# A change to a kernel

A Trainium2 kernel in Tile for eight cores. Each change is traced through the code before it is run; then its result is given, and at the end why.

## The inputs

From the reference program:

~~~python
kernel_name = 'mk_macaron_d1_jaxref_r8_9120e1'
_drawn_inputs = setup_float32
def setup_float32(seed: int=0):
    np.random.seed(seed)
    _w = jnp.asarray
    def _L0_attn_setup():
        import jax, jax.numpy as jnp
        import numpy as np
        import math
        NUM_HEADS = 16
        ROPE_BASE = 10000.0
        def _rope_cos_sin(seq_len, head_dim, dtype):
            half = head_dim // 2
            inv_freq = 1.0 / ROPE_BASE ** (jnp.arange(0, head_dim, 2, dtype=jnp.float32) / head_dim)
            t = jnp.arange(seq_len, dtype=jnp.float32)
            freqs = jnp.einsum('i,j->ij', t, inv_freq)
            cos = jnp.cos(freqs).astype(dtype)[None, None]
            sin = jnp.sin(freqs).astype(dtype)[None, None]
            return (cos, sin)
        def _apply_rope(x, cos, sin):
            half = x.shape[-1] // 2
            x1, x2 = (x[..., :half], x[..., half:])
            return jnp.concatenate([x1 * cos - x2 * sin, x2 * cos + x1 * sin], axis=-1)
        key = jax.random.key(0)
        ks = jax.random.split(key, 5)
        B, S, H = (2, 256, 256)
        scale = 1.0 / math.sqrt(H)
        return {'hidden_states': jax.random.normal(ks[0], (B, S, H), dtype=jnp.float32), 'Wq': jax.random.normal(ks[1], (H, H), dtype=jnp.float32) * scale, 'Wk': jax.random.normal(ks[2], (H, H), dtype=jnp.float32) * scale, 'Wv': jax.random.normal(ks[3], (H, H), dtype=jnp.float32) * scale, 'Wo': jax.random.normal(ks[4], (H, H), dtype=jnp.float32) * scale}
    _L0_attn_in = _L0_attn_setup()
    def _L0_ffn_setup():
        import jax, jax.numpy as jnp
        import numpy as np
        B, S, D = (2, 128, 256)
        E, F, TOP_K = (8, 176, 2)
        key = jax.random.key(0)
        k1, k2, k3, k4, k5 = jax.random.split(key, 5)
        scale = 0.02
        return {'hidden_states': jax.random.normal(k1, (B, S, D), jnp.float32), 'gate_w': jax.random.normal(k2, (E, D), jnp.float32) * scale, 'w_gate': jax.random.normal(k3, (E, D, F), jnp.float32) * scale, 'w_up': jax.random.normal(k4, (E, D, F), jnp.float32) * scale, 'w_down': jax.random.normal(k5, (E, F, D), jnp.float32) * scale}
    _L0_ffn_in = _L0_ffn_setup()
    _d = {'L0_attn_hidden_states': _L0_attn_in['hidden_states'], 'L0_attn_Wq': _L0_attn_in['Wq'], 'L0_attn_Wk': _L0_attn_in['Wk'], 'L0_attn_Wv': _L0_attn_in['Wv'], 'L0_attn_Wo': _L0_attn_in['Wo'], 'L0_ffn_gate_w': _L0_ffn_in['gate_w'], 'L0_ffn_w_gate': _L0_ffn_in['w_gate'], 'L0_ffn_w_up': _L0_ffn_in['w_up'], 'L0_ffn_w_down': _L0_ffn_in['w_down']}
    _x0 = _d['L0_attn_hidden_states']
    _d['L0_attn_hidden_states'] = jax.random.normal(jax.random.fold_in(jax.random.key(0), 1), (4, 1024, 256), dtype=_x0.dtype)
    del _x0
    return _d
def setup_float32(seed=0):
    import zlib
    import numpy as np
    out = dict(_drawn_inputs(seed))
    spreads = {}
    factors = {'L0_ffn_gate_w': 6.682,
     'L0_ffn_w_gate': 5.861,
     'L0_ffn_w_up': 5.803,
     'L0_ffn_w_down': 5.792}
    for name, (base, spread) in spreads.items():
        noise = np.random.default_rng([zlib.crc32(name.encode()), seed]).standard_normal(out[name].shape)
        drawn = base * np.exp(spread * noise) if base else spread * noise
        out[name] = jnp.asarray(drawn.astype(out[name].dtype))
    for name, factor in factors.items():
        out[name] = (out[name] * factor).astype(out[name].dtype)
    return out
def setup_inputs():
    return {k: jnp.asarray(v).astype(jnp.bfloat16) for k, v in setup_float32(0).items()}
~~~

## The kernel

This version passes the check below.

~~~python
import numpy as np
import concourse.bass as bass
from concourse import mybir
from concourse.libnrt import (
    PhysicalAddress,
    get_dma_mask_from_physical,
    logical_to_physical_core_id,
)
F32, BF16, F16 = mybir.dt.float32, mybir.dt.bfloat16, mybir.dt.float16
AF = mybir.ActivationFunctionType
ALU = mybir.AluOpType
AX = mybir.AxisListType
NODE = 128
P = 128
D = 256
E = 8
FF = 176
J = 11
HSC = 2.0**-6
def input_shard_spec():
    return {"L0_attn_hidden_states": (("core_a", "core_b"), None, None)}
def _tables():
    inv = 1.0 / 10000.0 ** (np.arange(0, 16, 2, dtype=np.float32) / np.float32(16))
    t = (2 * np.arange(512)[None, :] + np.arange(2)[:, None]).astype(np.float32)
    dim = np.arange(P) % 16
    ang = t[:, None, :] * inv[dim % 8].astype(np.float32)[None, :, None]
    sgn = np.where(dim < 8, -1.0, 1.0)[None, :, None]
    cs = np.stack([np.cos(ang), np.sin(ang) * sgn], 2)
    cs = cs.reshape(2, P, 2, 2, 256).transpose(0, 1, 3, 2, 4)
    return np.ascontiguousarray(cs.reshape(2, P, 1024)).astype(np.float16)
def _consts():
    k = np.arange(P)[:, None]
    q = np.arange(P)[None, :]
    out = np.zeros((2, P, 132), np.float32)
    out[0, :, :128] = k < q
    out[1, :, :128] = k <= q
    par = (np.arange(P) // 16) % 2
    out[:, :, 128] = par == 0
    out[:, :, 129] = par == 1
    return out
def kernel(tc, ins, outs):
    nc = tc.nc
    out = outs[0]
    x_d = ins["L0_attn_hidden_states"]
    cs_d = nc.inline_tensor(_tables(), name="rope_cs")
    cn_d = nc.inline_tensor(_consts(), name="diag_consts")
    pid = nc.sync.partition_id()
    par = pid % 2
    with (
        tc.sbuf_pool(name="per", bufs=1) as per,
        tc.sbuf_pool(name="tmp", bufs=3) as tmp,
        tc.sbuf_pool(name="ptp", bufs=4) as ptp,
        tc.psum_pool(name="pS", bufs=2) as pS,
        tc.psum_pool(name="pV", bufs=1) as pV,
        tc.psum_pool(name="pG", bufs=2) as pG,
        tc.psum_pool(name="pM", bufs=1) as pM,
    ):
        def T(shape, dt, name):
            return per.tile(shape, dt, name=name)
        xs = T([P, 4, D], BF16, "xs")
        xv = x_d.rearrange("b (s p two) d -> two p (b s) d", p=P, two=2)
        nc.sync.dma_start(out=xs[:], in_=xv[bass.ds(par, 1), :, :, :].rearrange("o p s d -> (o p) s d"))
        gw = T([E, D], BF16, "gw")
        nc.scalar.dma_start(out=gw[:], in_=ins["L0_ffn_gate_w"][:, :])
        wgl = T([P, E, 2, FF], BF16, "wgl")
        wul = T([P, E, 2, FF], BF16, "wul")
        nc.scalar.dma_start(out=wgl[:], in_=ins["L0_ffn_w_gate"].rearrange("e (p k) f -> p e k f", k=2))
        nc.sync.dma_start(out=wul[:], in_=ins["L0_ffn_w_up"].rearrange("e (p k) f -> p e k f", k=2))
        wd = T([P, J, D], BF16, "wd")
        nc.sync.dma_start(out=wd[:], in_=ins["L0_ffn_w_down"].rearrange("e f d -> (e f) d").rearrange("(p j) d -> p j d", j=J))
        wraw = T([P, 4, 2, D], BF16, "wraw")
        for i, n in enumerate(("Wq", "Wk", "Wv", "Wo")):
            nc.scalar.dma_start(out=wraw[:, i, :, :], in_=ins["L0_attn_" + n].rearrange("(a p) h -> p a h", p=P))
        cs = T([P, 2, 512], F16, "cs")
        nc.sync.dma_start(out=cs[:], in_=cs_d[bass.ds(par, 1), :, :].rearrange("o p (a c) -> (o p) a c", a=2))
        cn = T([P, 132], F32, "cn")
        nc.sync.dma_start(out=cn[:], in_=cn_d[bass.ds(par, 1), :, :].rearrange("o p c -> (o p) c"))
        wg = T([P, 2, E, FF], BF16, "wg")
        wu = T([P, 2, E, FF], BF16, "wu")
        for k in range(2):
            nc.vector.tensor_copy(wg[:, k, :, :], wgl[:, :, k, :])
        for k in range(2):
            nc.vector.tensor_copy(wu[:, k, :, :], wul[:, :, k, :])
        idf = T([P, P], F32, "idf")
        nc.gpsimd.memset(idf[:], 0.0)
        nc.gpsimd.affine_select(idf[:], idf[:], pattern=[[-1, P]], compare_op=ALU.not_equal, fill=1.0, base=0, channel_multiplier=1)
        idh = T([P, P], F16, "idh")
        nc.vector.tensor_copy(idh[:], idf[:])
        idb = T([P, P], BF16, "idb")
        nc.vector.tensor_copy(idb[:], idf[:])
        ones2 = T([P, 2, 32], BF16, "ones2")
        nc.gpsimd.memset(ones2[:], 0.0)
        nc.gpsimd.memset(ones2[:, 0, 0:16], 1.0)
        nc.gpsimd.memset(ones2[:, 1, 16:32], 1.0)
        mhalf = T([P, 2], F32, "mhalf")
        nc.gpsimd.memset(mhalf[:], -0.5)
        mone = T([P, 2], F32, "mone")
        nc.gpsimd.memset(mone[:], -1.0)
        kvo = [T([P, 1536], F16, f"kvo{i}") for i in range(2)]
        kvt = [T([P, 1536], F16, f"kvt{i}") for i in range(2)]
        for i in range(2):
            nc.gpsimd.memset(kvo[i][:, 512:], 0.0)
        recv = T([P, 2, 8, 512], BF16, "recv")
        maskT = T([P, P], BF16, "maskT")
        nc.vector.tensor_copy(maskT[:], cn[:, 0:128])
        wT = T([P, 4, 2, D], BF16, "wT")
        wR = T([P, 2, 2, D], BF16, "wR")
        for i in range(4):
            for kh in range(2):
                pt = pM.tile([P, D], BF16, name="pm")
                for a in range(2):
                    nc.tensor.transpose(pt[:, a * P:(a + 1) * P], (wraw[:, i, a, kh:D:2] if i < 3 else wraw[:, i, a, kh * P:(kh + 1) * P]), idb[:])
                nc.vector.tensor_copy(wT[:, i, kh, :], pt[:])
                if i < 2:
                    src = wT[:, i, kh, :].rearrange("p (h two d) -> p h two d", two=2, d=8)
                    dst = wR[:, i, kh, :].rearrange("p (h two d) -> p h two d", two=2, d=8)
                    for t in range(2):
                        nc.scalar.copy(dst[:, :, t, :], src[:, :, 1 - t, :])
        gT = T([P, 2, E], BF16, "gT")
        pt = pM.tile([P, 2, E], BF16, name="pm")
        for k in range(2):
            nc.tensor.transpose(pt[:, k, :], gw[:, k:D:2], idb[:E, :E])
        nc.vector.tensor_copy(gT[:], pt[:])
        def lnorm_T(src, name):
            mv = tmp.tile([P, 2, 2], F32, name="mv")
            for s in range(2):
                st = tmp.tile([P, 6], F32, name="st")
                nc.vector.bn_stats(st[:], src[:, s, :])
                nc.vector.bn_aggr(mv[:, s, :], st[:])
            ve = tmp.tile([P, 2], F32, name="ve")
            nc.gpsimd.tensor_scalar(ve[:], mv[:, :, 1], 1e-5, None, ALU.add)
            rs = tmp.tile([P, 2], F32, name="rs")
            nc.gpsimd.tensor_tensor(rs[:], ve[:], mhalf[:], ALU.pow)
            z = tmp.tile([P, 2, D], F16, name="z")
            pt = pM.tile([P, 2, 256], F16, name="pm")
            for s in range(2):
                nc.vector.tensor_scalar(z[:, s, :], src[:, s, :], mv[:, s, 0:1], rs[:, s:s + 1], ALU.subtract, ALU.mult)
                for k in range(2):
                    nc.tensor.transpose(pt[:, k, s * P:(s + 1) * P], z[:, s, k:D:2], idh[:])
            zT = tmp.tile([P, 2, 256], F16, name=name)
            nc.scalar.copy(zT[:], pt[:])
            return zT
        def ffn(src, dst):
            zT = lnorm_T(src, "zT")
            lp = pM.tile([P, 2, E], F32, name="pm")
            for s in range(2):
                for k in range(2):
                    nc.tensor.matmul(lp[:, s, :], zT[:, k, s * P:(s + 1) * P], gT[:, k, :], start=k == 0, stop=k == 1)
            lg = tmp.tile([P, 2, E], F32, name="lg")
            nc.vector.tensor_copy(lg[:], lp[:])
            mx = tmp.tile([P, 2, 8], F32, name="mx")
            dl = tmp.tile([P, 2, E], F32, name="dl")
            for s in range(2):
                nc.vector.max(mx[:, s, :], lg[:, s, :])
                nc.vector.tensor_scalar(dl[:, s, :], lg[:, s, :], mx[:, s, 0:1], None, ALU.subtract)
            ex = tmp.tile([P, 2, E], F32, name="ex")
            nc.scalar.activation(ex[:], dl[:], AF.Exp)
            em = tmp.tile([P, 2, E], F32, name="em")
            sm = tmp.tile([P, 2], F32, name="sm")
            wp = pM.tile([P, 256], F32, name="pm")
            for s in range(2):
                nc.vector.scalar_tensor_tensor(em[:, s, :], lg[:, s, :], mx[:, s, 1:2], ex[:, s, :], ALU.is_ge, ALU.mult, accum_out=sm[:, s:s + 1])
                wrep = tmp.tile([P, E, 16], F16, name="wrep")
                rsm = tmp.tile([P, 1], F32, name="rsm")
                nc.gpsimd.tensor_tensor(rsm[:], sm[:, s:s + 1], mone[:, 0:1], ALU.pow)
                nc.vector.tensor_scalar(wrep[:], em[:, s, :, None].broadcast_to([P, E, 16]), rsm[:], None, ALU.mult)
                nc.tensor.matmul(wp[:, s * P:(s + 1) * P], wrep[:].rearrange("p e c -> p (e c)"), idh[:], start=True, stop=True)
            wb = tmp.tile([P, 256], F16, name="wb")
            nc.scalar.copy(wb[:], wp[:])
            h = tmp.tile([P, J, 256], F16, name="h", bufs=2)
            for j in range(J):
                gu = pG.tile([P, 512], F32, name="gu")
                for i, w in enumerate((wg, wu)):
                    for k in range(2):
                        nc.tensor.matmul(gu[:, i * 256:(i + 1) * 256], w[:, k, :, :].rearrange("p e f -> p (e f)").rearrange("p (c j) -> p j c", j=J)[:, j, :], zT[:, k, :], start=k == 0, stop=k == 1)
                t = tmp.tile([P, 256], F32, name="th")
                nc.scalar.activation(t[:], gu[:, :256], AF.Tanh, scale=0.5)
                a = tmp.tile([P, 256], F32, name="aa")
                nc.vector.scalar_tensor_tensor(a[:], t[:], 1.0, gu[:, :256], ALU.add, ALU.mult)
                b = tmp.tile([P, 256], F16, name="bb")
                nc.vector.scalar_tensor_tensor(b[:], a[:], HSC, gu[:, 256:], ALU.mult, ALU.mult)
                nc.gpsimd.tensor_tensor(h[:, j, :], b[:], wb[:], ALU.mult)
            dp = pM.tile([P, 2, D], F32, name="pm")
            for s in range(2):
                for j in range(J):
                    nc.tensor.matmul(dp[:, s, :], h[:, j, s * P:(s + 1) * P], wd[:, j, :], start=j == 0, stop=j == J - 1)
            nc.vector.scalar_tensor_tensor(dst, dp[:], 0.25 / HSC, src, ALU.mult, ALU.add)
        x1 = [T([P, 2, D], F32, f"x1_{i}") for i in range(2)]
        x2 = [T([P, 2, D], F32, f"x2_{i}") for i in range(2)]
        yb = [T([P, 2, D], BF16, f"yb_{i}") for i in range(2)]
        qz = [T([P, 2, 2, 256], F16, f"qz_{i}") for i in range(2)]
        ctxT = [T([P, 2, 256], F16, f"ctx_{i}") for i in range(2)]
        def rope(which, zT, hh, dst):
            qp = pS.tile([P, 2, 512], F32, name="st")
            for m in range(2):
                for i, w in enumerate((wT, wR)):
                    for k in range(2):
                        nc.tensor.matmul(qp[:, m, i * 256:(i + 1) * 256], w[:, which, k, m * P:(m + 1) * P], zT[:, k, :], start=k == 0, stop=k == 1)
            ab = tmp.tile([P, 2, 512], F16, name="ab")
            nc.vector.tensor_tensor(ab[:], qp[:], cs[:, hh, None, :].broadcast_to([P, 2, 512]), ALU.mult)
            nc.vector.tensor_tensor(dst, ab[:, :, :256], ab[:, :, 256:], ALU.add)
        def qkv(hh):
            zT = lnorm_T(x1[hh], "z2T")
            rope(1, zT, hh, kvo[hh][:, :512].rearrange("p (m c) -> p m c", m=2))
            vp = pM.tile([P, 2, D], F32, name="pm")
            for s in range(2):
                for k in range(2):
                    nc.tensor.matmul(vp[:, s, :], zT[:, k, s * P:(s + 1) * P], wT[:, 2, k, :], start=k == 0, stop=k == 1)
            vo = kvo[hh][:, 512:].rearrange("p (g c) -> p g c", c=64)
            vi = vp[:].rearrange("p s (r c) -> p (s r) c", c=32)
            for e in range(2):
                nc.scalar.copy(vo[:, :, e * 48:e * 48 + 16], vi[:, :, e * 16:e * 16 + 16])
            qf = tmp.tile([P, 2, 256], F16, name="qf")
            rope(0, zT, hh, qf[:])
            for e in range(2):
                nc.vector.tensor_scalar(qz[hh][:, :, e, :], qf[:], cn[:, 128 + e:129 + e], None, ALU.mult)
        def kT(kv, m, g, kb):
            off = m * 256 + (kb % 2) * P
            return kv[kb // 2][32 * g:32 * g + 32, off:off + P]
        def vS(kv, kb, h):
            off = 512 + (kb % 2) * 512 + h * 32
            return kv[kb // 2][:, off:off + 32]
        def attention(qh):
            units = []
            for kb in range(2 * qh + 1):
                units += [(kvo, kb, "own"), (kvt, kb, "oth")]
            units.append((None, 2 * qh + 1, "both"))
            for m in range(2):
                pv = pV.tile([P, 2, 256], F32, name="pv")
                first = True
                for ui, (kv, kb, kind) in enumerate(units):
                    last = ui == len(units) - 1
                    sp = ptp.tile([P, 4, 512], BF16, name="sp")
                    for pp in range(2):
                        st = pS.tile([P, 2, 512], F32, name="st")
                        for e in range(2):
                            for o in range(2 if kind == "both" else 1):
                                for b in range(2):
                                    g = 2 * pp + b
                                    if kind == "both":
                                        c0, w, kvx, q0 = e * 256 + o * P, P, (kvo, kvt)[o], P
                                    else:
                                        c0, w, kvx, q0 = e * 256, 256, kv, 0
                                    nc.tensor.matmul(st[:, b, c0:c0 + w], kT(kvx, m, g, kb), qz[qh][32 * g:32 * g + 32, m, e, q0:], start=True, stop=True)
                        nc.scalar.activation(sp[:, 2 * pp:2 * pp + 2, :], st[:], AF.Exp, scale=0.25)
                        dv = sp[:, 2 * pp:2 * pp + 2, :].rearrange("p b (e c) -> p (b e) c", e=2)
                        if kind == "both" or (kb == 2 * qh and kind == "own"):
                            nc.gpsimd.affine_select(dv[:, :, :P], dv[:, :, :P], pattern=[[0, 4], [1, P]], compare_op=ALU.is_ge,
                                                    fill=0.0, base=0, channel_multiplier=-1)
                        if kind == "both" or (kb == 2 * qh and kind == "oth"):
                            o = P if kind == "both" else 0
                            nc.vector.tensor_tensor(dv[:, :, o:o + P], dv[:, :, o:o + P], maskT[:, None, :].broadcast_to([P, 4, P]), ALU.mult)
                    for e in range(2):
                        for o in range(2 if kind == "both" else 1):
                            if kind == "both":
                                c0, w, kvx, q0 = e * 256 + o * P, P, (kvo, kvt)[o], P
                            else:
                                c0, w, kvx, q0 = e * 256, 256, kv, 0
                            fin = last and e == 1 and o == 1
                            for t in range(2):
                                for g in range(4):
                                    lhs = vS(kvx, kb, m * 8 + 2 * g + e) if t == 0 else ones2[:, e, :]
                                    nc.tensor.matmul(pv[32 * g:32 * g + 32, t, q0:], lhs, sp[:, g, c0:c0 + w],
                                                     start=first and t == 0, stop=fin, skip_group_check=True)
                            first = False
                rden = tmp.tile([P, 256], F32, name="rden")
                nc.vector.reciprocal(rden[:], pv[:, 1, :])
                nc.vector.tensor_tensor(ctxT[qh][:, m, :], pv[:, 0, :], rden[:], ALU.mult)
        def outproj(qh):
            op = pM.tile([P, 2, D], F32, name="pm")
            for s in range(2):
                for m in range(2):
                    nc.tensor.matmul(op[:, s, :], ctxT[qh][:, m, s * P:(s + 1) * P], wT[:, 3, m, :], start=m == 0, stop=m == 1)
            nc.vector.tensor_tensor(x2[qh][:], op[:], x1[qh][:], ALU.add)
        phys = [[logical_to_physical_core_id(l, n, trn_type="TRN2") for l in range(NODE)] for n in range(2)]
        with tc.collective(
            replica_groups=[list(range(8))], sems=4, shared_outs=[kvt[0][:], kvt[1][:], recv[:]]
        ) as cc:
            def exchange(hh):
                for arm in tc.SwitchCoreId([mybir.EngineType.Pool], n=4 * NODE):
                    ph = phys[arm.node_id_4 & 1]
                    me = ph.index(arm.pa.phys)
                    dst = ph[me ^ 1]
                    pa = PhysicalAddress.from_phys(dst)
                    cc.remote_dma(kvt[hh][:], kvo[hh][:], remote_sem=cc.sems[hh], pid=pa.pnc, routing_id=pa.rid,
                                  dma_engine_mask=get_dma_mask_from_physical(arm.pa.phys, dst))
                cc.wait_inc(cc.sems[hh], 16, acquire=[kvt[hh][:]])
            def send_out(hh):
                for arm in tc.SwitchCoreId([mybir.EngineType.Pool], n=4 * NODE):
                    ph = phys[arm.node_id_4 & 1]
                    me = ph.index(arm.pa.phys)
                    r, base = me % 8, me - me % 8
                    dst = ph[base]
                    pa = PhysicalAddress.from_phys(dst)
                    if r:
                        cc.remote_dma(recv[:, hh, r, :], yb[hh][:].rearrange("p s d -> p (s d)"), remote_sem=cc.sems[2 + hh],
                                      pid=pa.pnc, routing_id=pa.rid, dma_engine_mask=get_dma_mask_from_physical(arm.pa.phys, dst))
                    else:
                        total = sum(bin(get_dma_mask_from_physical(ph[base + q], dst)).count("1") for q in range(1, 8))
                        cc.wait_inc(cc.sems[2 + hh], total, acquire=[recv[:]])
                ov = out.rearrange("b (s p two) d -> b two p s d", p=P, two=2)
                with tc.If(pid == 0):
                    for r in range(8):
                        src = yb[hh][:] if r == 0 else recv[:, hh, r, :].rearrange("p (s d) -> p s d", s=2)
                        nc.sync.dma_start(out=ov[r // 2, r % 2, :, 2 * hh:2 * hh + 2, :], in_=src)
            ffn(xs[:, 0:2, :], x1[0][:])
            qkv(0)
            exchange(0)
            ffn(xs[:, 2:4, :], x1[1][:])
            qkv(1)
            exchange(1)
            attention(0)
            outproj(0)
            ffn(x2[0][:], yb[0][:])
            send_out(0)
            attention(1)
            outproj(1)
            ffn(x2[1][:], yb[1][:])
            send_out(1)
~~~

## The check

Each version is built for the chip and then run in the instruction-level simulator with its race detector on. The run must end, and the outputs must be finite and agree with the reference within bounds. A version can fail by a data race, a semaphore race, a deadlock, NaN or inf, wrong values, a read of memory that it has not written, or a refusal by the build. The simulator fills memory that was never written with NaN and refuses most reads of bytes that still belong to an earlier tile. Tile gives a tile its slot at its first write; tiles of one tag take their slots in the order in which the code first writes them, while other ready work may be reordered; a deadlock over slots is found when the kernel is built.

## Change 1, to the kernel above

~~~diff
--- before.py
+++ after.py
@@ -49,7 +49,7 @@
     with (
         tc.sbuf_pool(name="per", bufs=1) as per,
         tc.sbuf_pool(name="tmp", bufs=3) as tmp,
-        tc.sbuf_pool(name="ptp", bufs=4) as ptp,
+        tc.sbuf_pool(name="ptp", bufs=5) as ptp,
         tc.psum_pool(name="pS", bufs=2) as pS,
         tc.psum_pool(name="pV", bufs=1) as pV,
         tc.psum_pool(name="pG", bufs=2) as pG,
@@ -57,224 +57,257 @@
     ):
         def T(shape, dt, name):
             return per.tile(shape, dt, name=name)
-        xs = T([P, 4, D], BF16, "xs")
-        xv = x_d.rearrange("b (s p two) d -> two p (b s) d", p=P, two=2)
-        nc.sync.dma_start(out=xs[:], in_=xv[bass.ds(par, 1), :, :, :].rearrange("o p s d -> (o p) s d"))
         gw = T([E, D], BF16, "gw")
-        nc.scalar.dma_start(out=gw[:], in_=ins["L0_ffn_gate_w"][:, :])
         wgl = T([P, E, 2, FF], BF16, "wgl")
         wul = T([P, E, 2, FF], BF16, "wul")
+        wd = T([P, J, D], BF16, "wd")
+        wraw = T([P, 4, 2, D], BF16, "wraw")
+        xs = T([P, 4, D], BF16, "xs")
+        cs = T([P, 2, 512], F16, "cs")
+        cn = T([P, 132], F32, "cn")
+        xv = x_d.rearrange("b (s p two) d -> two p (b s) d", p=P, two=2)
+        nc.scalar.dma_start(out=gw[:], in_=ins["L0_ffn_gate_w"][:, :])
         nc.scalar.dma_start(out=wgl[:], in_=ins["L0_ffn_w_gate"].rearrange("e (p k) f -> p e k f", k=2))
+        for hh in range(2):
+            nc.sync.dma_start(out=xs[:, 2 * hh:2 * hh + 2, :], in_=xv[bass.ds(par, 1), :, 2 * hh:2 * hh + 2, :].rearrange("o p s d -> (o p) s d"))
         nc.sync.dma_start(out=wul[:], in_=ins["L0_ffn_w_up"].rearrange("e (p k) f -> p e k f", k=2))
-        wd = T([P, J, D], BF16, "wd")
         nc.sync.dma_start(out=wd[:], in_=ins["L0_ffn_w_down"].rearrange("e f d -> (e f) d").rearrange("(p j) d -> p j d", j=J))
-        wraw = T([P, 4, 2, D], BF16, "wraw")
-        for i, n in enumerate(("Wq", "Wk", "Wv", "Wo")):
-            nc.scalar.dma_start(out=wraw[:, i, :, :], in_=ins["L0_attn_" + n].rearrange("(a p) h -> p a h", p=P))
-        cs = T([P, 2, 512], F16, "cs")
+        for i, n in ((1, "Wk"), (2, "Wv"), (0, "Wq"), (3, "Wo")):
+            nc.sync.dma_start(out=wraw[:, i, :, :], in_=ins["L0_attn_" + n].rearrange("(a p) h -> p a h", p=P))
         nc.sync.dma_start(out=cs[:], in_=cs_d[bass.ds(par, 1), :, :].rearrange("o p (a c) -> (o p) a c", a=2))
-        cn = T([P, 132], F32, "cn")
         nc.sync.dma_start(out=cn[:], in_=cn_d[bass.ds(par, 1), :, :].rearrange("o p c -> (o p) c"))
-        wg = T([P, 2, E, FF], BF16, "wg")
-        wu = T([P, 2, E, FF], BF16, "wu")
-        for k in range(2):
-            nc.vector.tensor_copy(wg[:, k, :, :], wgl[:, :, k, :])
-        for k in range(2):
-            nc.vector.tensor_copy(wu[:, k, :, :], wul[:, :, k, :])
+        mhalf = T([P, 2], F32, "mhalf")
+        nc.gpsimd.memset(mhalf[:], -0.5)
         idf = T([P, P], F32, "idf")
         nc.gpsimd.memset(idf[:], 0.0)
         nc.gpsimd.affine_select(idf[:], idf[:], pattern=[[-1, P]], compare_op=ALU.not_equal, fill=1.0, base=0, channel_multiplier=1)
         idh = T([P, P], F16, "idh")
         nc.vector.tensor_copy(idh[:], idf[:])
-        idb = T([P, P], BF16, "idb")
-        nc.vector.tensor_copy(idb[:], idf[:])
+        idb = T([P, 2, P], BF16, "idb")
+        nc.vector.tensor_copy(idb[:, 0, :], idf[:])
+        sw = idb[:, 1, :].rearrange("p (h two d) -> p h two d", two=2, d=8)
+        sf = idf[:].rearrange("p (h two d) -> p h two d", two=2, d=8)
+        for t in range(2):
+            nc.gpsimd.tensor_copy(sw[:, :, t, :], sf[:, :, 1 - t, :])
         ones2 = T([P, 2, 32], BF16, "ones2")
         nc.gpsimd.memset(ones2[:], 0.0)
         nc.gpsimd.memset(ones2[:, 0, 0:16], 1.0)
         nc.gpsimd.memset(ones2[:, 1, 16:32], 1.0)
-        mhalf = T([P, 2], F32, "mhalf")
-        nc.gpsimd.memset(mhalf[:], -0.5)
-        mone = T([P, 2], F32, "mone")
-        nc.gpsimd.memset(mone[:], -1.0)
         kvo = [T([P, 1536], F16, f"kvo{i}") for i in range(2)]
         kvt = [T([P, 1536], F16, f"kvt{i}") for i in range(2)]
-        for i in range(2):
-            nc.gpsimd.memset(kvo[i][:, 512:], 0.0)
-        recv = T([P, 2, 8, 512], BF16, "recv")
+        recv = T([P, 4, 8, D], BF16, "recv")
         maskT = T([P, P], BF16, "maskT")
-        nc.vector.tensor_copy(maskT[:], cn[:, 0:128])
-        wT = T([P, 4, 2, D], BF16, "wT")
-        wR = T([P, 2, 2, D], BF16, "wR")
-        for i in range(4):
-            for kh in range(2):
-                pt = pM.tile([P, D], BF16, name="pm")
-                for a in range(2):
-                    nc.tensor.transpose(pt[:, a * P:(a + 1) * P], (wraw[:, i, a, kh:D:2] if i < 3 else wraw[:, i, a, kh * P:(kh + 1) * P]), idb[:])
-                nc.vector.tensor_copy(wT[:, i, kh, :], pt[:])
-                if i < 2:
-                    src = wT[:, i, kh, :].rearrange("p (h two d) -> p h two d", two=2, d=8)
-                    dst = wR[:, i, kh, :].rearrange("p (h two d) -> p h two d", two=2, d=8)
-                    for t in range(2):
-                        nc.scalar.copy(dst[:, :, t, :], src[:, :, 1 - t, :])
+        wT = T([P, 4, 2, 2, D], BF16, "wT")
         gT = T([P, 2, E], BF16, "gT")
-        pt = pM.tile([P, 2, E], BF16, name="pm")
-        for k in range(2):
-            nc.tensor.transpose(pt[:, k, :], gw[:, k:D:2], idb[:E, :E])
-        nc.vector.tensor_copy(gT[:], pt[:])
-        def lnorm_T(src, name):
-            mv = tmp.tile([P, 2, 2], F32, name="mv")
-            for s in range(2):
-                st = tmp.tile([P, 6], F32, name="st")
-                nc.vector.bn_stats(st[:], src[:, s, :])
-                nc.vector.bn_aggr(mv[:, s, :], st[:])
-            ve = tmp.tile([P, 2], F32, name="ve")
-            nc.gpsimd.tensor_scalar(ve[:], mv[:, :, 1], 1e-5, None, ALU.add)
-            rs = tmp.tile([P, 2], F32, name="rs")
-            nc.gpsimd.tensor_tensor(rs[:], ve[:], mhalf[:], ALU.pow)
-            z = tmp.tile([P, 2, D], F16, name="z")
-            pt = pM.tile([P, 2, 256], F16, name="pm")
-            for s in range(2):
-                nc.vector.tensor_scalar(z[:, s, :], src[:, s, :], mv[:, s, 0:1], rs[:, s:s + 1], ALU.subtract, ALU.mult)
-                for k in range(2):
-                    nc.tensor.transpose(pt[:, k, s * P:(s + 1) * P], z[:, s, k:D:2], idh[:])
-            zT = tmp.tile([P, 2, 256], F16, name=name)
-            nc.scalar.copy(zT[:], pt[:])
-            return zT
-        def ffn(src, dst):
-            zT = lnorm_T(src, "zT")
-            lp = pM.tile([P, 2, E], F32, name="pm")
-            for s in range(2):
-                for k in range(2):
-                    nc.tensor.matmul(lp[:, s, :], zT[:, k, s * P:(s + 1) * P], gT[:, k, :], start=k == 0, stop=k == 1)
-            lg = tmp.tile([P, 2, E], F32, name="lg")
-            nc.vector.tensor_copy(lg[:], lp[:])
-            mx = tmp.tile([P, 2, 8], F32, name="mx")
-            dl = tmp.tile([P, 2, E], F32, name="dl")
-            for s in range(2):
-                nc.vector.max(mx[:, s, :], lg[:, s, :])
-                nc.vector.tensor_scalar(dl[:, s, :], lg[:, s, :], mx[:, s, 0:1], None, ALU.subtract)
-            ex = tmp.tile([P, 2, E], F32, name="ex")
-            nc.scalar.activation(ex[:], dl[:], AF.Exp)
-            em = tmp.tile([P, 2, E], F32, name="em")
-            sm = tmp.tile([P, 2], F32, name="sm")
-            wp = pM.tile([P, 256], F32, name="pm")
-            for s in range(2):
-                nc.vector.scalar_tensor_tensor(em[:, s, :], lg[:, s, :], mx[:, s, 1:2], ex[:, s, :], ALU.is_ge, ALU.mult, accum_out=sm[:, s:s + 1])
-                wrep = tmp.tile([P, E, 16], F16, name="wrep")
-                rsm = tmp.tile([P, 1], F32, name="rsm")
-                nc.gpsimd.tensor_tensor(rsm[:], sm[:, s:s + 1], mone[:, 0:1], ALU.pow)
-                nc.vector.tensor_scalar(wrep[:], em[:, s, :, None].broadcast_to([P, E, 16]), rsm[:], None, ALU.mult)
-                nc.tensor.matmul(wp[:, s * P:(s + 1) * P], wrep[:].rearrange("p e c -> p (e c)"), idh[:], start=True, stop=True)
-            wb = tmp.tile([P, 256], F16, name="wb")
-            nc.scalar.copy(wb[:], wp[:])
-            h = tmp.tile([P, J, 256], F16, name="h", bufs=2)
-            for j in range(J):
-                gu = pG.tile([P, 512], F32, name="gu")
-                for i, w in enumerate((wg, wu)):
-                    for k in range(2):
-                        nc.tensor.matmul(gu[:, i * 256:(i + 1) * 256], w[:, k, :, :].rearrange("p e f -> p (e f)").rearrange("p (c j) -> p j c", j=J)[:, j, :], zT[:, k, :], start=k == 0, stop=k == 1)
-                t = tmp.tile([P, 256], F32, name="th")
-                nc.scalar.activation(t[:], gu[:, :256], AF.Tanh, scale=0.5)
-                a = tmp.tile([P, 256], F32, name="aa")
-                nc.vector.scalar_tensor_tensor(a[:], t[:], 1.0, gu[:, :256], ALU.add, ALU.mult)
-                b = tmp.tile([P, 256], F16, name="bb")
-                nc.vector.scalar_tensor_tensor(b[:], a[:], HSC, gu[:, 256:], ALU.mult, ALU.mult)
-                nc.gpsimd.tensor_tensor(h[:, j, :], b[:], wb[:], ALU.mult)
-            dp = pM.tile([P, 2, D], F32, name="pm")
-            for s in range(2):
-                for j in range(J):
-                    nc.tensor.matmul(dp[:, s, :], h[:, j, s * P:(s + 1) * P], wd[:, j, :], start=j == 0, stop=j == J - 1)
-            nc.vector.scalar_tensor_tensor(dst, dp[:], 0.25 / HSC, src, ALU.mult, ALU.add)
+        wg = T([P, 2, E, FF], BF16, "wg")
+        wu = T([P, 2, E, FF], BF16, "wu")
         x1 = [T([P, 2, D], F32, f"x1_{i}") for i in range(2)]
         x2 = [T([P, 2, D], F32, f"x2_{i}") for i in range(2)]
         yb = [T([P, 2, D], BF16, f"yb_{i}") for i in range(2)]
         qz = [T([P, 2, 2, 256], F16, f"qz_{i}") for i in range(2)]
-        ctxT = [T([P, 2, 256], F16, f"ctx_{i}") for i in range(2)]
+        ctxT = [T([P, 2, P], F16, f"ctx_{i}") for i in range(4)]
+        uid = [0]
+        def U(shape, dt, name):
+            uid[0] += 1
+            return per.tile(shape, dt, name=f"{name}_u{uid[0]}")
+        def pair_T():
+            pt = pM.tile([P, 2, E], BF16, name="pm")
+            for k in range(2):
+                nc.tensor.transpose(pt[:, k, :], gw[:, k:D:2], idb[:E, 0, :E])
+            nc.vector.tensor_copy(gT[:], pt[:])
+        def weights_T():
+            for i in (1, 2, 0, 3):
+                ns = 2 if i < 2 else 1
+                for kh in range(2):
+                    pt = pV.tile([P, 2, D], F32, name="pv")
+                    for a in range(2):
+                        nc.tensor.matmul(pt[:, :ns, a * P:(a + 1) * P], (wraw[:, i, a, kh:D:2] if i < 3 else wraw[:, i, a, kh * P:(kh + 1) * P]),
+                                         idb[:, :ns, :], start=True, stop=True, skip_group_check=True)
+                    nc.scalar.copy(wT[:, i, kh, :ns, :], pt[:, :ns, :])
+                    yield
+        def lnorm_T(src, ns, zT):
+            mv = U([P, ns, 2], F32, "mv")
+            for s in range(ns):
+                st = U([P, 6], F32, "bst")
+                nc.vector.bn_stats(st[:], src[:, s, :])
+                nc.vector.bn_aggr(mv[:, s, :], st[:])
+            ve = U([P, ns], F32, "ve")
+            nc.vector.tensor_scalar(ve[:], mv[:, :, 1], 1e-5, None, ALU.add)
+            rs = U([P, ns], F32, "rs")
+            nc.gpsimd.tensor_tensor(rs[:], ve[:], mhalf[:, :ns], ALU.pow)
+            yield
+            z = U([P, ns, D], F16, "z")
+            pt = pM.tile([P, 2, ns * P], F16, name="pm")
+            for s in range(ns):
+                nc.vector.tensor_scalar(z[:, s, :], src[:, s, :], mv[:, s, 0:1], rs[:, s:s + 1], ALU.subtract, ALU.mult)
+                for k in range(2):
+                    nc.tensor.transpose(pt[:, k, s * P:(s + 1) * P], z[:, s, k:D:2], idh[:])
+            nc.scalar.copy(zT[:], pt[:])
+            yield
+        def ffn_in(src, ns):
+            st8 = {}
+            n = ns * P
+            zT = U([P, 2, n], F16, "zT")
+            wb = U([P, n], F16, "wb")
+            def steps():
+                yield from lnorm_T(src, ns, zT)
+                lp = pM.tile([P, ns, E], F32, name="pm")
+                for s in range(ns):
+                    for k in range(2):
+                        nc.tensor.matmul(lp[:, s, :], zT[:, k, s * P:(s + 1) * P], gT[:, k, :], start=k == 0, stop=k == 1)
+                lg = U([P, ns, E], F32, "lg")
+                nc.vector.tensor_copy(lg[:], lp[:])
+                mx = U([P, ns, 8], F32, "mx")
+                dl = U([P, ns, E], F32, "dl")
+                for s in range(ns):
+                    nc.vector.max(mx[:, s, :], lg[:, s, :])
+                    nc.vector.tensor_scalar(dl[:, s, :], lg[:, s, :], mx[:, s, 0:1], None, ALU.subtract)
+                ex = U([P, ns, E], F32, "ex")
+                nc.scalar.activation(ex[:], dl[:], AF.Exp)
+                em = U([P, ns, E], F32, "em")
+                sm = U([P, ns], F32, "sm")
+                for s in range(ns):
+                    nc.vector.scalar_tensor_tensor(em[:, s, :], lg[:, s, :], mx[:, s, 1:2], ex[:, s, :], ALU.is_ge, ALU.mult, accum_out=sm[:, s:s + 1])
+                rsm = U([P, ns], F32, "rsm")
+                nc.vector.reciprocal(rsm[:], sm[:])
+                wp = pM.tile([P, n], F32, name="pm")
+                for s in range(ns):
+                    wrep = U([P, E, 16], F16, "wrep")
+                    nc.vector.tensor_scalar(wrep[:], em[:, s, :, None].broadcast_to([P, E, 16]), rsm[:, s:s + 1], None, ALU.mult)
+                    nc.tensor.matmul(wp[:, s * P:(s + 1) * P], wrep[:].rearrange("p e c -> p (e c)"), idh[:], start=True, stop=True)
+                nc.scalar.copy(wb[:], wp[:])
+                yield
+            return zT, wb, steps()
+        def ffn_out(src, dst, ns, zT, wb, plan, tag):
+            n = ns * P
+            h = U([P, J, n], F16, "h")
+            dp = None
+            todo = []
+            def down(j):
+                nonlocal dp
+                if dp is None:
+                    dp = pM.tile([P, ns, D], F32, name="pm")
+                for s in range(ns):
+                    nc.tensor.matmul(dp[:, s, :], h[:, j, s * P:(s + 1) * P], wd[:, j, :], start=j == 0 and s == 0, stop=j == J - 1, skip_group_check=True)
+            j0 = 0
+            for which, nj in plan:
+                nj = min(nj, J - j0)
+                if nj == 0:
+                    break
+                if which == "st":
+                    gu = pS.tile([P, 2 * 512 // (2 * n), 2, n], F32, name="st")
+                else:
+                    gu = pG.tile([P, 512 // (2 * n), 2, n], F32, name="gu")
+                for jj in range(nj):
+                    for i, w in enumerate((wg, wu)):
+                        for k in range(2):
+                            nc.tensor.matmul(gu[:, jj, i, :], w[:, k, :, :].rearrange("p e f -> p (e f)").rearrange("p (c j) -> p j c", j=J)[:, j0 + jj, :], zT[:, k, :], start=k == 0, stop=k == 1, skip_group_check=True)
+                w_ = 512 if which == "st" else 256
+                t = tmp.tile([P, w_], F32, name=f"th{which}{tag}")[:, :nj * n].rearrange("p (a b) -> p a b", a=nj)
+                a = tmp.tile([P, w_], F32, name=f"aa{which}{tag}")[:, :nj * n].rearrange("p (a b) -> p a b", a=nj)
+                b = tmp.tile([P, w_], F16, name=f"bb{which}{tag}")[:, :nj * n].rearrange("p (a b) -> p a b", a=nj)
+                nc.scalar.activation(t, gu[:, :nj, 0, :], AF.Tanh, scale=0.5)
+                nc.vector.scalar_tensor_tensor(a, t, 1.0, gu[:, :nj, 0, :], ALU.add, ALU.mult)
+                nc.vector.scalar_tensor_tensor(b, a, HSC, gu[:, :nj, 1, :], ALU.mult, ALU.mult)
+                nc.gpsimd.tensor_tensor(h[:, j0:j0 + nj, :], b, wb[:, None, :].broadcast_to([P, nj, n]), ALU.mult)
+                todo += range(j0, j0 + nj)
+                while len(todo) > 3:
+                    down(todo.pop(0))
+                j0 += nj
+                yield
+            for j in todo:
+                down(j)
+            nc.vector.scalar_tensor_tensor(dst, dp[:], 0.25 / HSC, src, ALU.mult, ALU.add)
+            yield
         def rope(which, zT, hh, dst):
-            qp = pS.tile([P, 2, 512], F32, name="st")
+            ab = U([P, 2, 512], F16, "ab")
             for m in range(2):
-                for i, w in enumerate((wT, wR)):
+                qp = pG.tile([P, 512], F32, name="gu")
+                for i in range(2):
                     for k in range(2):
-                        nc.tensor.matmul(qp[:, m, i * 256:(i + 1) * 256], w[:, which, k, m * P:(m + 1) * P], zT[:, k, :], start=k == 0, stop=k == 1)
-            ab = tmp.tile([P, 2, 512], F16, name="ab")
-            nc.vector.tensor_tensor(ab[:], qp[:], cs[:, hh, None, :].broadcast_to([P, 2, 512]), ALU.mult)
+                        nc.tensor.matmul(qp[:, i * 256:(i + 1) * 256], wT[:, which, k, i, m * P:(m + 1) * P], zT[:, k, :], start=k == 0, stop=k == 1, skip_group_check=True)
+                nc.vector.tensor_tensor(ab[:, m, :], qp[:], cs[:, hh, :], ALU.mult)
             nc.vector.tensor_tensor(dst, ab[:, :, :256], ab[:, :, 256:], ALU.add)
         def qkv(hh):
-            zT = lnorm_T(x1[hh], "z2T")
+            zT = U([P, 2, 256], F16, "z2T")
+            yield from lnorm_T(x1[hh][:], 2, zT)
             rope(1, zT, hh, kvo[hh][:, :512].rearrange("p (m c) -> p m c", m=2))
+            yield
             vp = pM.tile([P, 2, D], F32, name="pm")
             for s in range(2):
                 for k in range(2):
-                    nc.tensor.matmul(vp[:, s, :], zT[:, k, s * P:(s + 1) * P], wT[:, 2, k, :], start=k == 0, stop=k == 1)
+                    nc.tensor.matmul(vp[:, s, :], zT[:, k, s * P:(s + 1) * P], wT[:, 2, k, 0, :], start=k == 0, stop=k == 1)
             vo = kvo[hh][:, 512:].rearrange("p (g c) -> p g c", c=64)
             vi = vp[:].rearrange("p s (r c) -> p (s r) c", c=32)
             for e in range(2):
                 nc.scalar.copy(vo[:, :, e * 48:e * 48 + 16], vi[:, :, e * 16:e * 16 + 16])
-            qf = tmp.tile([P, 2, 256], F16, name="qf")
+            yield "kv"
+            qf = U([P, 2, 256], F16, "qf")
             rope(0, zT, hh, qf[:])
             for e in range(2):
                 nc.vector.tensor_scalar(qz[hh][:, :, e, :], qf[:], cn[:, 128 + e:129 + e], None, ALU.mult)
+            yield
         def kT(kv, m, g, kb):
             off = m * 256 + (kb % 2) * P
             return kv[kb // 2][32 * g:32 * g + 32, off:off + P]
         def vS(kv, kb, h):
             off = 512 + (kb % 2) * 512 + h * 32
             return kv[kb // 2][:, off:off + 32]
-        def attention(qh):
-            units = []
-            for kb in range(2 * qh + 1):
-                units += [(kvo, kb, "own"), (kvt, kb, "oth")]
-            units.append((None, 2 * qh + 1, "both"))
-            for m in range(2):
-                pv = pV.tile([P, 2, 256], F32, name="pv")
-                first = True
-                for ui, (kv, kb, kind) in enumerate(units):
-                    last = ui == len(units) - 1
-                    sp = ptp.tile([P, 4, 512], BF16, name="sp")
-                    for pp in range(2):
-                        st = pS.tile([P, 2, 512], F32, name="st")
+        def attention(s):
+            units = [(kv, kb) for kb in range(s + 1) for kv in (kvo, kvt)]
+            pv = pV.tile([P, 2, 2, P], F32, name="pv")
+            q0 = (s % 2) * P
+            for ui, (kv, kb) in enumerate(units):
+                for m in range(2):
+                    st = pS.tile([P, 2, 2, 2, P], F32, name="st")
+                    for gp in range(2):
                         for e in range(2):
-                            for o in range(2 if kind == "both" else 1):
-                                for b in range(2):
-                                    g = 2 * pp + b
-                                    if kind == "both":
-                                        c0, w, kvx, q0 = e * 256 + o * P, P, (kvo, kvt)[o], P
-                                    else:
-                                        c0, w, kvx, q0 = e * 256, 256, kv, 0
-                                    nc.tensor.matmul(st[:, b, c0:c0 + w], kT(kvx, m, g, kb), qz[qh][32 * g:32 * g + 32, m, e, q0:], start=True, stop=True)
-                        nc.scalar.activation(sp[:, 2 * pp:2 * pp + 2, :], st[:], AF.Exp, scale=0.25)
-                        dv = sp[:, 2 * pp:2 * pp + 2, :].rearrange("p b (e c) -> p (b e) c", e=2)
-                        if kind == "both" or (kb == 2 * qh and kind == "own"):
-                            nc.gpsimd.affine_select(dv[:, :, :P], dv[:, :, :P], pattern=[[0, 4], [1, P]], compare_op=ALU.is_ge,
-                                                    fill=0.0, base=0, channel_multiplier=-1)
-                        if kind == "both" or (kb == 2 * qh and kind == "oth"):
-                            o = P if kind == "both" else 0
-                            nc.vector.tensor_tensor(dv[:, :, o:o + P], dv[:, :, o:o + P], maskT[:, None, :].broadcast_to([P, 4, P]), ALU.mult)
+                            for b in range(2):
+                                g = 2 * gp + b
+                                nc.tensor.matmul(st[:, b, gp, e, :], kT(kv, m, g, kb), qz[s // 2][32 * g:32 * g + 32, m, e, q0:q0 + P], start=True, stop=True, skip_group_check=True)
+                    sp = ptp.tile([P, 2, 2, 2, P], BF16, name="sp")
+                    nc.scalar.activation(sp[:].rearrange("p a b e q -> p (a b e q)"), st[:].rearrange("p a b e q -> p (a b e q)"), AF.Exp, scale=0.25)
+                    if kb == s:
+                        dv = sp[:].rearrange("p a b e q -> p (a b e) q")
+                        if kv is kvo:
+                            nc.gpsimd.affine_select(dv, dv, pattern=[[0, 8], [1, P]], compare_op=ALU.is_ge, fill=0.0, base=0, channel_multiplier=-1)
+                        else:
+                            nc.vector.tensor_tensor(dv, dv, maskT[:, None, :].broadcast_to([P, 8, P]), ALU.mult)
+                    last = ui == len(units) - 1 and m == 1
                     for e in range(2):
-                        for o in range(2 if kind == "both" else 1):
-                            if kind == "both":
-                                c0, w, kvx, q0 = e * 256 + o * P, P, (kvo, kvt)[o], P
-                            else:
-                                c0, w, kvx, q0 = e * 256, 256, kv, 0
-                            fin = last and e == 1 and o == 1
-                            for t in range(2):
-                                for g in range(4):
-                                    lhs = vS(kvx, kb, m * 8 + 2 * g + e) if t == 0 else ones2[:, e, :]
-                                    nc.tensor.matmul(pv[32 * g:32 * g + 32, t, q0:], lhs, sp[:, g, c0:c0 + w],
-                                                     start=first and t == 0, stop=fin, skip_group_check=True)
-                            first = False
-                rden = tmp.tile([P, 256], F32, name="rden")
-                nc.vector.reciprocal(rden[:], pv[:, 1, :])
-                nc.vector.tensor_tensor(ctxT[qh][:, m, :], pv[:, 0, :], rden[:], ALU.mult)
-        def outproj(qh):
-            op = pM.tile([P, 2, D], F32, name="pm")
-            for s in range(2):
+                        for t in range(2):
+                            for g in range(4):
+                                lhs = vS(kv, kb, m * 8 + 2 * g + e) if t == 0 else ones2[:, e, :]
+                                nc.tensor.matmul(pv[32 * g:32 * g + 32, m, t, :], lhs, sp[:, g % 2, g // 2, e, :],
+                                                 start=ui + m + e + t == 0, stop=last and e + t == 2, skip_group_check=True)
+                    yield
+            rden = U([P, 2, P], F32, "rden")
+            nc.vector.reciprocal(rden[:], pv[:, :, 1, :])
+            nc.vector.tensor_tensor(ctxT[s][:], pv[:, :, 0, :], rden[:], ALU.mult)
+            yield
+        def outproj(s0, ns):
+            op = pM.tile([P, ns, D], F32, name="pm")
+            for s in range(ns):
                 for m in range(2):
-                    nc.tensor.matmul(op[:, s, :], ctxT[qh][:, m, s * P:(s + 1) * P], wT[:, 3, m, :], start=m == 0, stop=m == 1)
-            nc.vector.tensor_tensor(x2[qh][:], op[:], x1[qh][:], ALU.add)
+                    nc.tensor.matmul(op[:, s, :], ctxT[s0 + s][:, m, :], wT[:, 3, m, 0, :], start=m == 0, stop=m == 1)
+            sl = slice(s0 % 2, s0 % 2 + ns)
+            nc.vector.tensor_tensor(x2[s0 // 2][:, sl, :], op[:], x1[s0 // 2][:, sl, :], ALU.add)
+            yield
+        def run(*gens):
+            for g in gens:
+                for _ in g:
+                    pass
+        def chain(*gens):
+            for g in gens:
+                yield from g
+        def mix(a, na, b, nb):
+            for i, _ in enumerate(a):
+                if i % na == na - 1:
+                    for _ in range(nb):
+                        next(b, None)
         phys = [[logical_to_physical_core_id(l, n, trn_type="TRN2") for l in range(NODE)] for n in range(2)]
         with tc.collective(
-            replica_groups=[list(range(8))], sems=4, shared_outs=[kvt[0][:], kvt[1][:], recv[:]]
+            replica_groups=[list(range(8))], sems=6, shared_outs=[kvt[0][:], kvt[1][:], recv[:]]
         ) as cc:
             def exchange(hh):
                 for arm in tc.SwitchCoreId([mybir.EngineType.Pool], n=4 * NODE):
@@ -284,8 +317,9 @@
                     pa = PhysicalAddress.from_phys(dst)
                     cc.remote_dma(kvt[hh][:], kvo[hh][:], remote_sem=cc.sems[hh], pid=pa.pnc, routing_id=pa.rid,
                                   dma_engine_mask=get_dma_mask_from_physical(arm.pa.phys, dst))
-                cc.wait_inc(cc.sems[hh], 16, acquire=[kvt[hh][:]])
-            def send_out(hh):
+                cc.wait_inc(cc.sems[hh], 16, acquire=[kvt[hh][:]], expected_ns=3000)
+            def send_out(i, s0, ns):
+                y = yb[s0 // 2][:, s0 % 2:s0 % 2 + ns, :]
                 for arm in tc.SwitchCoreId([mybir.EngineType.Pool], n=4 * NODE):
                     ph = phys[arm.node_id_4 & 1]
                     me = ph.index(arm.pa.phys)
@@ -293,27 +327,66 @@
                     dst = ph[base]
                     pa = PhysicalAddress.from_phys(dst)
                     if r:
-                        cc.remote_dma(recv[:, hh, r, :], yb[hh][:].rearrange("p s d -> p (s d)"), remote_sem=cc.sems[2 + hh],
+                        cc.remote_dma(recv[:, s0:s0 + ns, r, :], y, remote_sem=cc.sems[2 + i],
                                       pid=pa.pnc, routing_id=pa.rid, dma_engine_mask=get_dma_mask_from_physical(arm.pa.phys, dst))
                     else:
                         total = sum(bin(get_dma_mask_from_physical(ph[base + q], dst)).count("1") for q in range(1, 8))
-                        cc.wait_inc(cc.sems[2 + hh], total, acquire=[recv[:]])
+                        cc.wait_inc(cc.sems[2 + i], total, acquire=[recv[:, s0:s0 + ns, :, :]])
                 ov = out.rearrange("b (s p two) d -> b two p s d", p=P, two=2)
                 with tc.If(pid == 0):
                     for r in range(8):
-                        src = yb[hh][:] if r == 0 else recv[:, hh, r, :].rearrange("p (s d) -> p s d", s=2)
-                        nc.sync.dma_start(out=ov[r // 2, r % 2, :, 2 * hh:2 * hh + 2, :], in_=src)
-            ffn(xs[:, 0:2, :], x1[0][:])
-            qkv(0)
+                        src = y if r == 0 else recv[:, s0:s0 + ns, r, :]
+                        nc.sync.dma_start(out=ov[r // 2, r % 2, :, s0:s0 + ns, :], in_=src)
+            pair_T()
+            z0, w0, g0 = ffn_in(xs[:, 0:2, :], 2)
+            z1, w1, g1 = ffn_in(xs[:, 2:4, :], 2)
+            run(g0)
+            for w, wl in ((wg, wgl), (wu, wul)):
+                for k in range(2):
+                    nc.vector.tensor_copy(w[:, k, :, :], wl[:, :, k, :])
+            run(g1)
+            wt = weights_T()
+            solo = [("st", 2), ("gu", 1), ("gu", 1)] * 3
+            main = ffn_out(xs[:, 0:2, :], x1[0][:], 2, z0, w0, solo, 0)
+            next(main), next(main)
+            for i in range(2):
+                nc.gpsimd.memset(kvo[i][:, 512:], 0.0)
+            mix(main, 1, wt, 1)
+            run(wt)
+            nc.vector.tensor_copy(maskT[:], cn[:, 0:128])
+            q0 = qkv(0)
+            for tok in q0:
+                if tok == "kv":
+                    break
             exchange(0)
-            ffn(xs[:, 2:4, :], x1[1][:])
-            qkv(1)
+            run(q0)
+            a0 = chain(attention(0), attention(1))
+            f1 = ffn_out(xs[:, 2:4, :], x1[1][:], 2, z1, w1, [("st", 2), ("st", 2)] + [("gu", 1)] * 7, 1)
+            next(f1), next(f1), next(f1)
+            mix(f1, 1, a0, 1)
+            q1 = qkv(1)
+            for tok in q1:
+                next(a0, None)
+                if tok == "kv":
+                    break
             exchange(1)
-            attention(0)
-            outproj(0)
-            ffn(x2[0][:], yb[0][:])
-            send_out(0)
-            attention(1)
-            outproj(1)
-            ffn(x2[1][:], yb[1][:])
-            send_out(1)
+            run(q1)
+            run(a0)
+            a1 = chain(attention(2), attention(3))
+            over = [("gu", 1)] * 11
+            run(outproj(0, 2))
+            z2, w2, g2 = ffn_in(x2[0][:], 2)
+            mix(g2, 1, a1, 1)
+            mix(ffn_out(x2[0][:], yb[0][:], 2, z2, w2, over, 0), 1, a1, 1)
+            run(outproj(2, 1))
+            z3, w3, g3 = ffn_in(x2[1][:, 0:1, :], 1)
+            mix(g3, 1, a1, 1)
+            mix(ffn_out(x2[1][:, 0:1, :], yb[1][:, 0:1, :], 1, z3, w3, [("gu", 2)] * 6, 1), 1, a1, 1)
+            send_out(0, 0, 2)
+            run(a1)
+            send_out(1, 2, 1)
+            run(outproj(3, 1))
+            z4, w4, g4 = ffn_in(x2[1][:, 1:2, :], 1)
+            run(g4)
+            run(ffn_out(x2[1][:, 1:2, :], yb[1][:, 1:2, :], 1, z4, w4, [("gu", 2), ("gu", 2), ("st", 4), ("st", 4)], 0))
+            send_out(2, 3, 1)
~~~

### Trace

1. Hunks in order.
- Pools: `ptp` goes from 4 to 5 buffers.
- Loads: reordered; `xs` loads in two halves, and the attention weights move to the sync queue.
- Constants: `idb` becomes `[P, 2, P]` with a swapped identity, `mone` goes, and the `kvo` memsets move later.
- `recv` becomes `[P, 4, 8, D]`; `wT` gains a swapped copy and replaces `wR`; `ctxT` becomes four tiles.
- `weights_T` uses matmuls into tag `pv`; `lnorm_T`, `ffn_in`, `ffn_out`, `qkv`, `attention` and `outproj` become generators with unique `U` tiles.
- `rope` moves to tag `gu`; `attention` handles one 128-query block, with `st` `[P, 2, 2, 2, P]`.
- Collective: `sems=6`, `expected_ns=3000`, three `send_out` calls over slices of `recv`.
- Driver: `run`, `chain` and `mix` interleave attention with the FFN.

2. Weights. Does `idb[:, :ns, :]` reproduce `wT` and `wR`? Output row m, column n is `W[perm(n), m]`, and `sw[:, :, t, :]` from `sf[:, :, 1 - t, :]` swaps the 8-wide halves within 16. That equals the removed copies. Products with 0 or 1 are exact, so the cast to BF16 loses nothing. `wT[:, 2, k, 0, :]` and `wT[:, 3, m, 0, :]` read the plane that ns=1 writes; planes 0 and 1 are written for i=0,1.

3. PSUM space. `st` is 1024 fp32, two banks, times 2 buffers = 4; `pv` 512 fp32, one; `gu` 2; `pm` 1. Eight banks. The FFN form gives `[P, 2, 2, 256]` or `[P, 4, 2, 128]`, both 1024 fp32.

4. SBUF in bytes, with small tiles rounded to 32. Fixed tiles come to 92,384. The `U` tiles: three two-block FFN fronts 10,848, two one-block fronts 3,776, `h` 3*5,632 + 2*2,816 = 22,528, two `qkv` 14,656, four `rden` 4,096; together 55,904. Temporaries: 3*(2048+2048+1024) for `st` and half that for `gu`, over two tags, 46,080. `sp` is 5*2048 = 10,240. Total 204,608, against about 212,992 usable. It fits.

5. FFN plans. `solo` gives 2+1+1 twice, then 2+1 = 11, and the next trip breaks at `nj == 0`. `f1` is 4+7 = 11. `[("gu", 2)] * 6` ends with one; the last plan is 2+2+4+3. Widths never exceed 512 or 256.

6. Can `dp` lose its sum because only j=0, s=0 has start? That start clears the whole bank's bits, so s=1, j=0 overwrites and later trips add. `pv` works alike: each quadrant starts once at `ui + m + e + t == 0`, and m=1 first writes clear bits. The Trainium skill describes `first_mm` clearing this bank-by-quadrant region.

7. Can `pm`, with one slot, deadlock while `dp` is held over yields? In `mix(main, 1, wt, 1)` the partner writes `pv`. In the later mixes the partner is attention, which writes `pv`, `st` and `sp`. Each `ffn_out` ends before the next `pm` tile: `f1` before `q1`, and x2[0]'s before `outproj(2, 1)`. No cycle appears.

8. Is `ctxT[2]` written before `outproj(2, 1)`? Attention(2) has 6 units * 2 + 1 = 13 yields. `g2` advances it 3 times and the 11-step FFN plus its final yield 12, giving 15. It is complete. `run(a1)` precedes `outproj(3, 1)`. For `a0`, 5+9 = 14 yields, advanced 7 by `f1` and 4 by `q1`, then drained by `run(a0)`.

9. Exchange. At token "kv", `rope(1)` and both V copies have been emitted, and the memset of `kvo[i][:, 512:]` precedes them. Attention 0 and 1 read `kvt[0]` only, since kb//2 = 0; attention 2 and 3 come after `exchange(1)`. `qz[1]` is complete by `run(q1)`. The helper's handling of `expected_ns` is not printed.

10. `send_out`. Semaphores are 2, 3 and 4 of six, one per call, and the total counts the same seven senders. `recv[:, s0:s0 + ns, r, :]` and `y` are both `[P, ns, D]`. Slices 0:2, 2:3 and 3:4 are disjoint and each is acquired before its read.

11. Masks. `kb == s` masks `own` with q - k >= 0 and `oth` with `maskT`; earlier blocks are unmasked. Eight groups of 128 match `[[0, 8], [1, P]]`.

12. Score matmuls: which rows and banks? The operands are `kT(...)` at partitions `32 * g`, K=32, so g selects the row tile. The output is `st[:, b, gp, e, :]` with `g = 2 * gp + b`. Stride of b is 512 fp32, so bank b. Within bank 0: gp=0 is row tile 0, gp=1 is row tile 64. Within bank 1: row tiles 32 and 96. Before the change, `st[:, b, c0:c0 + w]` had g = 2*pp + b with a fresh tile per pp, so each bank of a tile had one row tile.

13. Does anything separate them? Order per tile: g0 bank 0, g1 bank 1, g0 bank 0, g1 bank 1, then g2 bank 0, g3 bank 1, repeated. The first g2 is two issues after the last g0, each with 128 columns. All outputs cover 128 partitions, so all quadrants overlap. The Trainium skill on TensorE says different row groups run concurrently, starts about 4 ns apart, so g2 can begin while g0 streams. Its PSUM page says different row tiles must not access one bank at once and that software must synchronise them; this raised PSUM_COLLISION at four or more columns. Both are on the tensor engine, where queue order carries no wait, and Tile excepts row tiles from its bank safety. The first attention trip already has this pattern. The bank alternation over b avoids adjacent clashes but not the g0 to g2 one.

14. Forecast. Space, slots, masks and dependencies close. The one place left open is the `st` layout: two row tiles write one bank with nothing ordering them beyond issue order. Whether the detector reports a pair two issues apart is uncertain; if it does, a PSUM bank conflict in the first attention unit comes first. The unseen keyword `expected_ns` is a lesser risk.

Verdict before the run: it fails with a data race (chance of passing: 46 in 100).

### Result

The version was refused by the build.

~~~text
AssertionError: expected contiguous dims after the partition dim: ap=[[8192, 128], [2048, 2], [1, 256]]
~~~

## Trying a fix

The message rejects an access pattern whose dimensions after the partition are not contiguous. Its row of 8192 elements is `recv`, `[P, 4, 8, D]`: 4*8*256. For one fixed `r`, `recv[:, s0:s0 + ns, r, :]` steps 8*256 = 2048 between its two s blocks, each 256 long. Those are the destination's numbers in `send_out(0, 0, 2)`; `y` would step 256. The change set this off by putting s outside r. Step 10 compared shapes, not strides. A repair can give each sender one run of ns*256 elements. Putting r outermost in all of `recv` would scatter the `acquire` slice, so each call's region is instead viewed sender-first. Sender, receiver and output read must share that view. The calls with ns = 1 have no gap and use it too.

~~~diff
--- before.py
+++ after.py
@@ -321,4 +321,5 @@
             def send_out(i, s0, ns):
                 y = yb[s0 // 2][:, s0 % 2:s0 % 2 + ns, :]
+                rv = recv[:, s0:s0 + ns, :, :].rearrange("p s r d -> p (s r d)").rearrange("p (r c) -> p r c", r=8)
                 for arm in tc.SwitchCoreId([mybir.EngineType.Pool], n=4 * NODE):
                     ph = phys[arm.node_id_4 & 1]
@@ -328,5 +329,5 @@
                     pa = PhysicalAddress.from_phys(dst)
                     if r:
-                        cc.remote_dma(recv[:, s0:s0 + ns, r, :], y, remote_sem=cc.sems[2 + i],
+                        cc.remote_dma(rv[:, r, :], y.rearrange("p s d -> p (s d)"), remote_sem=cc.sems[2 + i],
                                       pid=pa.pnc, routing_id=pa.rid, dma_engine_mask=get_dma_mask_from_physical(arm.pa.phys, dst))
                     else:
@@ -336,5 +337,5 @@
                 with tc.If(pid == 0):
                     for r in range(8):
-                        src = y if r == 0 else recv[:, s0:s0 + ns, r, :]
+                        src = y if r == 0 else rv[:, r, :].rearrange("p (s d) -> p s d", s=ns)
                         nc.sync.dma_start(out=ov[r // 2, r % 2, :, s0:s0 + ns, :], in_=src)
             pair_T()
~~~

Each destination becomes a single run of 512 or 256 elements, and sender 7 ends exactly at the region's end. Regions stay disjoint, `acquire` still covers every byte read, and space and counts do not change. The refusal came before scheduling, so slots, the space total and the races are untested. The main hidden risk is the `st` layout of steps 12 and 13, where two row tiles write one bank; a report of it is possible but less likely than a pass. Chance of passing: 66 in 100.

The patched version failed with a data race.

~~~text
concourse.bass_interp.WorkerRaceCondition: Worker process crashed during simulation: 1 (exit code 1), 2 (exit code 1), 3 (exit code 1), 4 (exit code 1), 5 (exit code 1), 6 (exit code 1), 7 (exit code 1), 8 (exit code 1)
Worker 1 raised bass_rust.PsumBankConflict: PSUM bank conflict (core 0): PE WRITE(st_1095) and the earlier PE WRITE(st_1095) both use PSUM bank 2, partitions 0-31, and nothing orders them: the earlier instruction is PE instruction #330 and engine PE is only synchronized with PE instructions through #308. PSUM collision: two Tensor Engine matmuls from different row tiles (stationary operands at SBUF partitions 0 and 64, tiling mode 32x128) write the same PSUM bank quadrant (partitions 0-127 and 0-127) without ordering. The PE array runs different row tiles of one tiling mode concurrently; on tr [cut]
[cut]
~~~

### A second try, on top of the first

The first try's cause was right: the build now finishes, and the fault of steps 12 and 13, which the refusal hid, shows. The message names two `st` writes in PSUM bank 2 from row tiles 0 and 64, mode 32x128. These are g = 0 and g = 2: `kT` starts at 32 * g, and `st[:, b, gp, e, :]` puts both into bank b = 0. The earlier write is PE instruction #330, and PE is synchronised only through #308. The change caused this by moving `gp` inside one `st` tile; g = 1 and g = 3 share bank b = 1 likewise. A repair can give each bank one row tile. Exchanging the roles of m and gp does so: one tile per pair of g, holding both m, with the `pv` loops and flags following.

~~~diff
--- before.py
+++ after.py
@@ -259,11 +259,11 @@
             q0 = (s % 2) * P
             for ui, (kv, kb) in enumerate(units):
-                for m in range(2):
+                for gp in range(2):
                     st = pS.tile([P, 2, 2, 2, P], F32, name="st")
-                    for gp in range(2):
+                    for m in range(2):
                         for e in range(2):
                             for b in range(2):
                                 g = 2 * gp + b
-                                nc.tensor.matmul(st[:, b, gp, e, :], kT(kv, m, g, kb), qz[s // 2][32 * g:32 * g + 32, m, e, q0:q0 + P], start=True, stop=True, skip_group_check=True)
+                                nc.tensor.matmul(st[:, b, m, e, :], kT(kv, m, g, kb), qz[s // 2][32 * g:32 * g + 32, m, e, q0:q0 + P], start=True, stop=True, skip_group_check=True)
                     sp = ptp.tile([P, 2, 2, 2, P], BF16, name="sp")
                     nc.scalar.activation(sp[:].rearrange("p a b e q -> p (a b e q)"), st[:].rearrange("p a b e q -> p (a b e q)"), AF.Exp, scale=0.25)
@@ -274,11 +274,13 @@
                         else:
                             nc.vector.tensor_tensor(dv, dv, maskT[:, None, :].broadcast_to([P, 8, P]), ALU.mult)
-                    last = ui == len(units) - 1 and m == 1
-                    for e in range(2):
-                        for t in range(2):
-                            for g in range(4):
-                                lhs = vS(kv, kb, m * 8 + 2 * g + e) if t == 0 else ones2[:, e, :]
-                                nc.tensor.matmul(pv[32 * g:32 * g + 32, m, t, :], lhs, sp[:, g % 2, g // 2, e, :],
-                                                 start=ui + m + e + t == 0, stop=last and e + t == 2, skip_group_check=True)
+                    last = ui == len(units) - 1
+                    for m in range(2):
+                        for e in range(2):
+                            for t in range(2):
+                                for b in range(2):
+                                    g = 2 * gp + b
+                                    lhs = vS(kv, kb, m * 8 + 2 * g + e) if t == 0 else ones2[:, e, :]
+                                    nc.tensor.matmul(pv[32 * g:32 * g + 32, m, t, :], lhs, sp[:, b, m, e, :],
+                                                     start=ui + m + e + t == 0, stop=last and m + e + t == 3, skip_group_check=True)
                     yield
             rden = U([P, 2, P], F32, "rden")
~~~

Each `st` bank now receives only g = 2 * gp + b, so one row tile; a reused slot waits for the `Exp` that read it. Both `st` tiles, the eight mask groups, all shapes and the two yields per unit stay. Each `pv` quadrant still has one start before its other writes, because a g is touched by one gp only. Space and slots already passed the build. A race in the exchanges or outputs, or wrong values, hidden by the early stop, remains possible. Chance of passing: 80 in 100.

The patched version passed the check.

The run confirms both repairs together: the build accepts the flattened sends, and the detector finds no race. The sends alone had already got past the build. The patched version was not run on a chip. The last patch cures the fault: each `st` bank now has one row tile, with no wait added. It gives up only the change's grouping of all four g of one m in one `st` and `sp` tile.

## Why change 1 failed

The contiguity rule comes from the build's message alone. The kernel before the change kept to it because r stood ahead of the blocks: `recv[:, hh, r, :]` over `[P, 2, 8, 512]` made each sender's 512 elements one run, and the source was flattened by `rearrange("p s d -> p (s d)")`. The first patch meets the layout rule rather than hiding the pattern from the check.

The second fault's rule is the one that step 13 takes from the Trainium skill's page on PSUM: different row tiles may not write one bank in the same quadrants at once, and software must order them. Queue order is not enough for this, and Tile adds nothing to it between two TensorE accesses of one tile. The earlier kernel was protected by its fresh `st` tile for each `pp`, whose slot waits for the earlier tile's last use. So this fault is one of the hardware as well as of the detector.

On a chip. The build refuses this version, so no program exists and nothing reaches a chip.

The trace in hindsight. Step 10 failed. It noted that `recv[:, s0:s0 + ns, r, :]` and `y` are both `[P, ns, D]` and stopped at shape, so the remote destination's strides were assumed harmless. The removed lines flattened the source to `"p (s d)"` against a contiguous `recv[:, hh, r, :]`, which hinted at the form expected.

Steps 12 and 13 hold: the first try's run reported the two row tiles in one `st` bank as soon as the build let the version through. Step 14's statement that the `st` layout was the one place left open is false, since the `recv` slice was open too. Its verdict of a data race named the second fault and missed the refusal by the build that came first.

The `ptp` edit bears on neither message.

To carry over. When a change re-lays out a buffer that `cc.remote_dma` writes, compute the step and count of every dim after the partition for the largest slice sent, and compare each step with the contiguous one; equal shapes on both sides do not show it. When it regroups matmuls that use only part of the array's rows (K of 32 or 64, for example), list the row tiles that write each PSUM bank in each quadrant of 32 partitions: different row tiles of one tiling mode in the same bank and quadrant need an ordering beyond the queue.
